# A change to a kernel

A Trainium2 kernel in raw Bass. Each change is traced through the code before it is run; then its result is given, and at the end why.

## The inputs

From the reference program:

~~~python
kernel_name = 'mk_gnn_preln_d2_gnn_r32_62fa8a'
~~~

The reference program's inputs, by name, type and shape:

~~~text
x: float32 [1250, 128]
src: int32 [20000]
dst: int32 [20000]
edge_attr_4: float32 [20000, 4]
L0_gnn_W: float32 [128, 128]
L0_gnn_b_W: float32 [128]
L0_gnn_a_src: float32 [128]
L0_gnn_a_dst: float32 [128]
L0_gnn_a_b: float32 [1]
L0_gnn_res_W: float32 [128, 128]
L0_gnn_res_b: float32 [128]
L0_gnn_Wi: float32 [384, 128]
L0_gnn_Wh_g: float32 [384, 128]
L0_gnn_bi: float32 [384]
L0_gnn_bh: float32 [384]
L1_gnn_W_edge: float32 [4, 128, 128]
L1_gnn_b_edge: float32 [4, 128]
L1_gnn_W_ih: float32 [384, 128]
L1_gnn_W_hh: float32 [384, 128]
L1_gnn_b_ih: float32 [384]
L1_gnn_b_hh: float32 [384]
~~~

## The kernel

This version passes the check below. Parts that the changes do not touch are left out, as marked.

~~~python
from contextlib import ExitStack
from collections import namedtuple
import numpy as np
import concourse.bass as bass
from concourse import mybir
ALU = mybir.AluOpType
ACT = mybir.ActivationFunctionType
AX = mybir.AxisListType
F32 = mybir.dt.float32
F16 = mybir.dt.float16
BF16 = mybir.dt.bfloat16
F8 = mybir.dt.float8e4
I32 = mybir.dt.int32
U16 = mybir.dt.uint16
P = 128
N = 1250
E = 20000
TYPES = 4
STEPS = 4
NT = -(-N // P)
NP = NT * P
LAST = N - (NT - 1) * P
ET = -(-E // P)
EFULL = E // P
EREST = E - EFULL * P
GROUP = 4
RING = 2 * GROUP
SLOW = 5
LANE_PART = 20
WIN = 64
SUB = WIN // 2
NW = NP // WIN
NS = NP // SUB
ETP = -(-ET // GROUP) * GROUP
assert ETP % LANE_PART == 0 and ETP % SLOW == 0
SLOTS = NW * ETP
CELLS = NT * WIN
HALF = CELLS // 2
CH = 256
NCH = NP // CH
BASE = 16
ROOM = 22627.0
UNIT = 512.0
LOW_NIBBLES = 0x0F0F
READY = 8
NG = (NCH + 1) // 2
SLOPE = 0.2
CEIL = 1e30
EPS = 1e-5
FAR = 1e30
LOWEST = -1e20
PAD_DST = 1 << 13
W_GAT, W_RES, W_GI, W_GH, W_IH, W_HH, W_EDGE, NWT = 0, 1, 2, 5, 8, 11, 14, 18
B_W, A_SRC, A_DST, B_RES, B_GI, B_GH, B_IH, B_HH, B_EDGE, NB = 0, 1, 2, 3, 4, 7, 10, 13, 16, 20
def build(nc, x, src, dst, attr, W, b_W, a_src, a_dst, a_b, res_W, res_b, Wi, Wh_g, bi, bh,
          W_edge, b_edge, W_ih, W_hh, b_ih, b_hh, out):
    with ExitStack() as ctx:
        def sb(name, shape, dt):
            return ctx.enter_context(nc.sbuf_tensor(name, shape, dt))
        def ps(name, shape, dt=F32):
            return ctx.enter_context(nc.psum_tensor(name, shape, dt))
        def sem(name):
            return ctx.enter_context(nc.semaphore(name))
        def sems(tag, names):
            return namedtuple("Semaphores", names)(*(sem(tag + n) for n in names.split()))
# ... lines 66 to 68 left out
        iota = sb("iota", [P, CELLS], F16)
# ... lines 70 to 82 left out
        def carve(shape, dt, size):
            lo, n = used[0], size * int(np.prod(shape))
            used[0] += n
            assert used[0] <= 2 * ETP * P
            v = store[:, lo // 2:(lo + n) // 2]
            if dt != BF16:
                v = v.bitcast(dt)
            names = "abcd"[:len(shape)]
            return v.rearrange(f"p ({' '.join(names)}) -> p {' '.join(names)}",
                               **dict(zip(names[1:], shape[1:]))) if len(shape) > 1 else v
# ... lines 93 to 117 left out
        half_hot = cell_hot[:].rearrange("p u c -> p (u c)")[:, 0:RING * HALF].rearrange("p (u c) -> p u c", u=RING)
# ... lines 119 to 123 left out
        count_sum = sb("count_sum", [P, NT], F32)
        excess = sb("excess", [P, NT * P], BF16)
# ... lines 126 to 136 left out
        absent = sb("absent", [P, NT * P], F32)
# ... lines 138 to 155 left out
        hn = sb("hn", [P, NT, P], F32)
        hT = sb("hT", [P, NP], F32)
        probT = sb("probT", [P, NP], F32)
# ... lines 159 to 163 left out
        Wh = sb("Wh", [P, NT, P + 1], F32)
        attn = sb("attn", [P, NT, P], F32)
        biasT = probT
        h1 = sb("h1", [P, NP], F32)
        edge_rows = sb("edge_rows", [P, TYPES * P], F32)
        edge_sq = sb("edge_sq", [P, TYPES], F32)
        edge_b = sb("edge_b", [P, TYPES], F32)
        edge_q = sb("edge_q", [P, 4], F32)
# ... lines 172 to 174 left out
        spread = attn[:, TYPES:2 * TYPES]
# ... lines 176 to 194 left out
        bcol = sb("bcol", [P, NB], F32)
        gb = sb("gb", [P, 2, 4], F32)
        x1 = wn[:, 0:NT]
        big = ps("big", [P, 4, 512])
        small = ps("small", [P, 4, 512])
        psA, psB, psC, psD = (small[:, q] for q in range(4))
        smallf = small[:].rearrange("p b c -> p (b c)")
        bigf = big[:].rearrange("p b c -> p (b c)")
        L = sems("ld_", "attr src dst x w0 w1 w2 w3 w4 w5 w6 bias ab out")
        C = sems("c_", "iota pads const ident ident16 free lane_no")
        S0 = sems("s0_", "chain lane_rows lanes_T lanes16 rows ranks ranks_T best best_T table fields_T fields b_diag "
                  "w_T w_sb bias_sb hn stats var rstd norm lanes "
                  "h_T h_sb b_cols proj_ps proj folded Wh_ps Wh s_ps s_rows s_flat s_dst s_lift")
        E1 = sems("e_", "sq link bound gates scale bias wide w_T w_sb spread rows_ps rows")
        K = sems("k_", "cellw taken pair slot window evac digits countT absent counted excess rowmax logit "
                 "lmax shift bent exps probs probT probsb agg denom recip attn")
        G = sems("g_", "a_ps aS gates rz z uu vv n dd ee h turn")
        T = sems("t_", "ps full hi lo")
        X = sems("x_", "ps sum stats mv var rstd norm hn hT_ps hT")
        F = sems("f_", "ps out")
        V = sems("v_", "total total_ps verdict general")
        Z = sems("z_", "start weights cells slot pair window counts sums kept biased zero nodes nodes_sb taken")
        block = ctx.enter_context(nc.Block())
        def fwin(f):
            return f.rearrange("p (i d) -> p i d", i=NT)
        def there(n):
            return not isinstance(n, int) or 0 <= n < NT
        def later(n, k=1):
            return not isinstance(n, int) or n >= k
        def edge_tiles(eng, j, ahead):
            word = eng.value_load(table[0:1, j:j + 1], min_val=0, max_val=65536 * (ETP + 1))
            first, second, tiles = eng.snap(word & 255), eng.snap((word >> 8) & 255), eng.snap(word >> 16)
            total = eng.alloc_register()
            eng.reg_mov(total, ahead + 2 * tiles)
            return (first, second, tiles, ahead), eng.snap(total, min_val=0, max_val=4 * NS * ETP)
        def sub_tile(first, k):
            return nc.s_assert_within(first + k, 0, ETP - GROUP, skip_runtime_bounds_check_because=
                                      "first is a tile of edges, and the groups from it on end within ETP")
        def slow_tile(s, J, t):
            return NT + (s * NT + J) * TYPES + t
        def slow_edges(n, half, k, u):
            return (n * 2 + half) * ETP + k * SLOW + u
        def cell_banks(layer, k):
            pair = k % 2 if layer == 1 else (0, 0, 1, 0, 1)[k]
            return ((big[:, 2], big[:, 3]), (psB, psC))[pair]
        def width(layer, c):
            return min(CH, N - c * CH) if layer == 1 else CH
        def gather_bank(s, c):
            return (psD, psA)[(NG * s + c // 2) % 2][:, c % 2 * CH:c % 2 * CH + width(1, c)]
        def nodes_bank(c):
            return big[:, c, 0:CH] if c < 2 else psA[:, 0:CH]
# ... lines 246 to 274 left out
        def _(pool):
# ... lines 276 to 292 left out
            def norm_scale():
                pool.wait_ge(S0.var, 1)
                g.tensor_tensor(rstd[:], var_e[:], power[:], ALU.pow).then_inc(S0.rstd, 1)
            pool.wait_ge(C.const, 5)
            norm_scale()
            pool.wait_ge(S0.bias_sb, 1)
            pool.wait_ge(E1.sq, 1)
            be = bcol[:, B_EDGE:B_EDGE + TYPES]
            g.tensor_tensor(edge_b[:], be, be, ALU.mult)
            g.tensor_scalar(edge_sq[:], edge_sq[:], 256.0, None, ALU.mult).then_inc(E1.link, 1)
            pool.wait_ge(E1.link, 1)
            g.tensor_tensor(edge_sq[:], edge_sq[:], edge_b[:], ALU.add).then_inc(E1.link, 1)
            pool.wait_ge(E1.link, 2)
            g.tensor_tensor(edge_q[:, 0:2], edge_sq[:, 0:2], edge_sq[:, 2:4], ALU.add).then_inc(E1.link, 1)
            pool.wait_ge(E1.link, 3)
            g.tensor_tensor(edge_q[:, 2:3], edge_q[:, 0:1], edge_q[:, 1:2], ALU.add).then_inc(E1.link, 1)
            pool.wait_ge(E1.link, 4)
            g.tensor_scalar(edge_q[:, 2:3], edge_q[:, 2:3], 1e-30, None, ALU.add).then_inc(E1.link, 1)
            pool.wait_ge(E1.link, 5)
            g.tensor_tensor(edge_q[:, 3:4], edge_q[:, 2:3], power[:, 0:1], ALU.pow).then_inc(E1.bound, 1)
            for l, (gi, gh) in enumerate(((B_GI, B_GH), (B_IH, B_HH))):
                g.tensor_tensor(gb[:, l, 0:2], bcol[:, gi:gi + 2], bcol[:, gh:gh + 2], ALU.add).then_inc(E1.gates, 1)
                g.tensor_scalar(gb[:, l, 2:3], bcol[:, gi + 2:gi + 3], 1.0, None, ALU.mult).then_inc(E1.gates, 1)
                g.tensor_scalar(gb[:, l, 3:4], bcol[:, gh + 2:gh + 3], 0.5, None, ALU.mult).then_inc(E1.gates, 1)
            pool.wait_ge(E1.gates, 6)
            g.tensor_scalar(gb[:, :, 0:2], gb[:, :, 0:2], 0.5, None, ALU.mult).then_inc(E1.gates, 1)
            pool.wait_ge(E1.scale, 1)
            g.tensor_tensor(edge_b[:], be, edge_up[:, 0:1].to_broadcast([P, TYPES]), ALU.mult).then_inc(E1.bias, 1)
            def chunk_scale(y, c):
                i = slice(2 * c, 2 * c + 2)
                pool.wait_ge(X.var, y + 1)
                g.tensor_tensor(rstd[:, i], var_e[:, i], power[:, i], ALU.pow).then_inc(X.rstd, 1)
            def slow_cells(n, J):
                pool.wait_ge(Z.window, 2 * n + 1)
                for half in range(2):
                    last = g.tensor_tensor(cell_w[:, half], fields[:, 2],
                                           base_w[:, bass.ds(2 * J + half, 1)].to_broadcast([P, ETP]), ALU.subtract)
                last.then_inc(Z.cells, 1)
            for c in range(NCH):
                chunk_scale(c, c)
            pool.wait_ge(V.general, 1)
            flag = pool.value_load(general[0:1, 0:1], min_val=0, max_val=1)
            with pool.If(flag):
# ... lines 336 to 344 left out
        def _(act):
# ... lines 346 to 366 left out
            def layernorm_relu(tiles):
                for i in tiles:
                    last = a.activation(hn[:, i], xn[:, i], ACT.Relu, bias=nmr[:, i:i + 1],
                                        scale=rstd[:, i:i + 1])
                return last
            def evac(J, half):
                act.wait_ge(K.window, 2 * J + half + 1)
                if J > 0:
                    act.wait_ge(K.digits, J)
                o = packed.rearrange("p (i d) -> p i d", i=NT)[:, :, half * WIN:(half + 1) * WIN]
                a.copy(o.rearrange("p i (b d) -> p b i d", b=2),
                       big[:, 2 * half:2 * half + 2, 0:HALF].rearrange("p b (i d) -> p b i d", d=SUB)
                       ).then_inc(K.evac, 1)
            def absences(n):
                act.wait_ge(K.countT, n + 1)
                if later(n):
                    act.wait_ge(K.exps, n)
                a.activation(absent[:], smallf[:, 0:NP], ACT.Relu, bias=far[:, 0:1], scale=-FAR).then_inc(K.absent, 1)
            def counts_out(n, total=None):
                if later(n):
                    act.wait_ge(K.probs, n)
                a.activation(count[:], smallf[:, 0:NP], ACT.Copy, accum_out=total).then_inc(K.counted, 1)
            def excesses(n):
                act.wait_ge(K.counted, n + 1)
                if n > 0:
                    act.wait_ge(K.excess, n)
                a.activation(excess[:], count[:], ACT.Relu, bias=few[:, 0:1],
                             accum_out=excess_sum[:, n:n + 1]).then_inc(K.excess, 1)
            def exponentials(n):
                act.wait_ge(K.bent, n + 1)
                act.wait_ge(K.shift, n + 1)
                if later(n):
                    act.wait_ge(K.probT, n)
                a.activation(exp_a[:], bent[:], ACT.Exp, bias=shift_col[:, 0:1]).then_inc(K.exps, 1)
            def probs_out(n):
                act.wait_ge(K.probT, n + 1)
                if later(n):
                    act.wait_ge(K.agg, n)
                a.copy(probT[:], smallf[:, 0:NP]).then_inc(K.probsb, 1)
            def attn_out(n, J):
                act.wait_ge(K.recip, n + 1)
                a.activation(attn[:, bass.ds(J, 1)].rearrange("p a d -> p (a d)"), psD[:, 0:P], ACT.Copy,
                             scale=denom_r[:, 0:1]).then_inc(K.attn, 1)
            def turn(J):
                if there(J - 1):
                    evac(J - 1, 1)
                if there(J - 3):
                    probs_out(J - 3)
                if there(J - 4):
                    attn_out(J - 4, J - 4)
                if there(J - 2):
                    exponentials(J - 2)
                if there(J):
                    evac(J, 0)
                if there(J - 1):
                    absences(J - 1)
                    counts_out(J - 1, count_sum[:, J - 1:J])
                    excesses(J - 1)
            act.wait_ge(S0.w_T, 1)
            a.copy(w_gat[:, 0:P], psA[:, 0:P])
            a.copy(wT[:, W_RES], psA[:, P:2 * P]).then_inc(S0.w_sb, 1)
            a.copy(bcol[:], psA[:, 2 * P:2 * P + NB]).then_inc(S0.bias_sb, 1)
            act.wait_ge(C.const, 5)
            act.wait_ge(S0.bias_sb, 1)
            a.activation(b_cols[:], ones[:], ACT.Copy, scale=bcol[:, B_W:B_W + 1]).then_inc(S0.b_cols, 1)
            act.wait_ge(C.ident, 1)
            a.activation(b_diag[:], ident[:], ACT.Copy, scale=bcol[:, B_W:B_W + 1]).then_inc(S0.b_diag, 1)
            act.wait_ge(S0.proj_ps, 1)
            a.copy(proj[:], psA[:, 0:4]).then_inc(S0.proj, 1)
            act.wait_ge(S0.proj, 1)
            act.wait_ge(L.ab, 16)
# ... lines 438 to 479 left out
            def attention_in(g, c):
                act.wait_ge(G.a_ps, g + 1)
                if g >= 2:
                    act.wait_ge(G.gates, g - 1)
                a.activation(aS[:, g % 2], big[:, c % 2, 0:CH], ACT.Identity,
                             bias=bcol[:, B_RES:B_RES + 1]).then_inc(G.aS, 1)
            def cell_gates(layer, g, q, k, w, first=False):
                bank_rz, bank_n = cell_banks(layer, k)
                act.wait_ge(G.gates, g + 1)
                if not first:
                    act.wait_ge(G.ee, g - 1)
                a.activation(rz[:, q, 0, 0:w], bank_rz[:, 0:w], ACT.Tanh, bias=gb[:, layer, 0:1], scale=0.5)
                a.activation(hnb[:, q, 0:w], bank_n[:, CH:CH + w], ACT.Identity, bias=gb[:, layer, 3:4],
                             scale=0.5).then_inc(G.rz, 1)
                a.activation(rz[:, q, 1, 0:w], bank_rz[:, CH:CH + w], ACT.Tanh, bias=gb[:, layer, 1:2],
                             scale=0.5).then_inc(G.z, 1)
            def cell_new(g, q, w, first=False):
                act.wait_ge(G.vv, g + 1)
                if not first:
                    act.wait_ge(G.h, g - 1)
                a.activation(nn[:, q, 0:w], vv[:, q, 0:w], ACT.Tanh).then_inc(G.n, 1)
            def first_gates(c):
                cell_gates(0, c, c % 2, c, CH, c < 2)
            def first_new(c):
                cell_new(c, c % 2, CH, c < 2)
            def second_norm(y, c):
                act.wait_ge(X.norm, y + 1)
                for i in (2 * c, 2 * c + 1):
                    last = a.activation(hn[:, i], x1[:, i], ACT.Relu, bias=nmr[:, i:i + 1], scale=rstd[:, i:i + 1])
                last.then_inc(X.hn, 1)
            def second_h(y, c):
                act.wait_ge(X.hT_ps, y + 1)
                a.copy(h1[:, c * CH:(c + 1) * CH], big[:, c % 2, 0:CH]).then_inc(X.hT, 1)
            def split_hi(s, i):
                act.wait_ge(T.full, NT * s + i + 1)
                a.copy(m16[s % 2][:, i, 0], full[:, i % 2]).then_inc(T.hi, 1)
            evac(NT - 1, 1)
            probs_out(NT - 3)
            attn_out(NT - 4, NT - 4)
            exponentials(NT - 2)
            absences(NT - 1)
            act.wait_ge(E1.gates, 7)
            attention_in(0, 0)
            counts_out(NT - 1, count_sum[:, NT - 1:NT])
            first_gates(0)
# ... lines 525 to 564 left out
            def slow_counts(n):
                act.wait_ge(Z.window, 2 * n + 3)
                o = count32.rearrange("p (i d) -> p i d", i=NT)
                for half in range(2):
                    last = a.copy(o[:, :, half * WIN:(half + 1) * WIN].rearrange("p i (b d) -> p b i d", b=2),
                                  big[:, 2 * half:2 * half + 2, 0:HALF].rearrange("p b (i d) -> p b i d", d=SUB))
                last.then_inc(Z.counts, 1)
            def step(s):
                for c in range(NCH):
                    g = NCH * (s + 1) + c
                    cell_gates(1, g, g % 2, g, width(1, c))
                    cell_new(g, g % 2, width(1, c))
                    if s < STEPS - 1:
                        for i in ((), (0, 1, 2, 3), (), (4, 5, 6, 7), (8, 9))[c]:
                            split_hi(s + 1, i)
# ... lines 580 to 617 left out
        def _(dve):
            v = nc.vector
            n = [0]
            def link(ins):
                n[0] += 1
                ins.then_inc(S0.chain, 1)
                dve.wait_ge(S0.chain, n[0])
# ... lines 625 to 668 left out
            def edge_scales():
                dve.wait_ge(E1.bound, 1)
                up, down = edge_up[:].bitcast(I32), edge_down[:, 0:1].bitcast(I32)
                link(v.tensor_scalar(edge_up[:], edge_q[:, 3:4], ROOM, None, ALU.mult))
                link(v.tensor_scalar(up, up, 23, 23, ALU.logical_shift_right, ALU.logical_shift_left))
                v.tensor_scalar(down, up, -1.0, float(263 << 23), ALU.mult, ALU.add).then_inc(E1.scale, 1)
            def window_cells(j, half):
                if j >= 2:
                    dve.wait_ge(K.pair, ends[j - 2])
                v.tensor_scalar(cell_w[:, half], fields[:, 2], -float(CELLS * j), None, ALU.add).then_inc(K.cellw, 1)
            dve.wait_ge(S0.stats, 1)
            v.tensor_scalar(var_e[:], mv[:, :, 1], EPS, None, ALU.add).then_inc(S0.var, 1)
            dve.wait_ge(S0.best_T, 1)
            dve.wait_ge(C.const, 5)
# ... lines 683 to 693 left out
            link(v.scalar_tensor_tensor(rg_n[:, 2], begin[:, :, 1], 256.0, begin[:, :, 0], ALU.mult, ALU.add))
            v.scalar_tensor_tensor(table[:], tiles_of, 65536.0, rg_n[:, 2], ALU.mult, ALU.add).then_inc(S0.table, 1)
            dve.wait_ge(S0.fields, 2)
            window_cells(0, 0)
# ... lines 698 to 704 left out
                                       lanes16[:, k:k + LANE_PART].unsqueeze(1).to_broadcast([P, P, LANE_PART]),
                                       lane_no[:], ALU.is_equal)
            last.then_inc(S0.lanes, 1)
            def one_hots(j, half, tiles_of):
                first, second, tiles, ahead = tiles_of
                dve.wait_ge(K.cellw, j + 1)
                dve.sem_inc(K.taken, 1)
                with dve.Fori(0, tiles, GROUP) as k:
                    before = dve.snap(ahead + 2 * k)
                    for b, begin in enumerate((first, second)):
                        tile = sub_tile(begin, k)
                        for u in range(0, GROUP, 2):
                            dve.wait_ge(K.slot, before + b * GROUP + u + 2)
                            for q in (u, u + 1):
                                last = v.tensor_scalar(half_hot[:, b * GROUP + q], iota[:, b * HALF:(b + 1) * HALF],
                                                       cell_w[:, half, bass.ds(tile + q, 1)],
                                                       fields[:, 1, bass.ds(tile + q, 1)],
                                                       ALU.is_equal, ALU.mult)
                            last.then_inc(K.pair, 2)
            def read_digits(n):
                dve.wait_ge(K.evac, 2 * n + 2)
                pk = packed.rearrange("p (i d) -> p i d", i=NT)
                v.tensor_scalar(nibbles[:, 0, :, n * P:(n + 1) * P], pk, LOW_NIBBLES, None, ALU.bitwise_and)
                v.tensor_scalar(nibbles[:, 1, :, n * P:(n + 1) * P], pk, 4, LOW_NIBBLES,
                                ALU.logical_shift_right, ALU.bitwise_and).then_inc(K.digits, 1)
            def row_max(n, J):
                dve.wait_ge(K.absent, n + 1)
                if not isinstance(n, int):
                    dve.sem_inc(Z.taken, 1)
                v.tensor_tensor_reduce(masked[:], s_rows[:], absent[:], 1.0, LOWEST, ALU.subtract, ALU.max,
                                       top_col[:, 0:1]).then_inc(K.rowmax, 1)
                dve.wait_ge(K.rowmax, n + 1)
                sd = s_dst[:, bass.ds(J, 1)]
                v.scalar_tensor_tensor(bent[:], masked[:], s_lift[:, bass.ds(J, 1)], s_flat[:], ALU.add,
                                       ALU.max).then_inc(K.bent, 1)
                v.scalar_tensor_tensor(logit_col[:], top_col[:], s_low[:, 0:1], sd, ALU.max, ALU.add).then_inc(K.logit, 1)
                dve.wait_ge(K.logit, n + 1)
                v.scalar_tensor_tensor(lmax_col[:], logit_col[:], SLOPE, logit_col[:], ALU.mult,
                                       ALU.max).then_inc(K.lmax, 1)
                dve.wait_ge(K.lmax, n + 1)
                if later(n):
                    dve.wait_ge(K.exps, n)
                v.scalar_tensor_tensor(shift_col[:], sd, SLOPE, lmax_col[:], ALU.mult,
                                       ALU.subtract).then_inc(K.shift, 1)
            def weigh(n):
                dve.wait_ge(K.exps, n + 1)
                dve.wait_ge(K.counted, n + 1)
                v.scalar_tensor_tensor(exp_a[:], exp_a[:], CEIL, count[:], ALU.min, ALU.mult).then_inc(K.probs, 1)
            def reciprocals(n):
                dve.wait_ge(K.agg, n + 1)
                v.tensor_scalar(denom[:], psD[:, P:P + 1], 1e-30, None, ALU.max).then_inc(K.denom, 1)
                dve.wait_ge(K.denom, n + 1)
                if later(n):
                    dve.wait_ge(K.attn, n)
                v.reciprocal(denom_r[:], denom[:]).then_inc(K.recip, 1)
            def next_range(j):
                if j < NW:
                    ranges[j], ends[j] = edge_tiles(dve, j, ends[j - 1])
            def turn(J):
                if there(J):
                    one_hots(2 * J, 0, ranges[2 * J])
                if there(J - 1):
                    read_digits(J - 1)
                if there(J + 1):
                    window_cells(2 * J + 2, 0)
                if there(J - 2):
                    weigh(J - 2)
                next_range(2 * J + 1)
                next_range(2 * J + 2)
                if there(J):
                    one_hots(2 * J + 1, 1, ranges[2 * J + 1])
                if there(J - 1):
                    row_max(J - 1, J - 1)
                if there(J + 1):
                    window_cells(2 * J + 3, 1)
                if there(J - 3):
                    reciprocals(J - 3)
            dve.wait_ge(S0.table, 1)
            dve.sem_inc(K.slot, RING)
            ranges, ends = {}, {-1: 0}
            next_range(0)
            for J in range(NT):
                turn(J)
                if J == 0:
                    dve.wait_ge(S0.s_dst, 1)
                    v.tensor_scalar(s_lift[:], s_dst[:], 1.0 - SLOPE, None, ALU.mult).then_inc(S0.s_lift, 1)
                    dve.wait_ge(S0.s_flat, 1)
                    v.tensor_reduce(s_low[:], s_rows[:], AX.X, ALU.min).then_inc(S0.s_lift, 1)
# ... lines 793 to 795 left out
            def totals():
                dve.wait_ge(K.counted, NT)
                dve.wait_ge(K.excess, NT)
                v.tensor_reduce(total[:, 0:1], count_sum[:], AX.X, ALU.add)
                v.tensor_reduce(total[:, 1:2], excess_sum[:], AX.X, ALU.add).then_inc(V.total, 1)
            def verdicts():
                dve.wait_ge(V.total_ps, 1)
                v.tensor_scalar(verdict[:, 0:1], psA[0:1, 0:1], float(E), None, ALU.not_equal)
                v.tensor_scalar(verdict[:, 1:2], psA[0:1, 1:2], 0.0, None, ALU.is_gt).then_inc(V.verdict, 1)
                dve.wait_ge(V.verdict, 1)
                v.tensor_tensor(general[:], verdict[:, 0:1], verdict[:, 1:2], ALU.max).then_inc(V.general, 1)
            def cell_front(layer, g, q, k, w, first=False):
                dve.wait_ge(G.rz, g + 1)
                if later(g):
                    dve.wait_ge(G.vv, g)
                v.scalar_tensor_tensor(uu[:, 0:w], rz[:, q, 0, 0:w], 1.0, hnb[:, q, 0:w], ALU.add,
                                       ALU.mult).then_inc(G.uu, 1)
                dve.wait_ge(G.uu, g + 1)
                if not first:
                    dve.wait_ge(G.n, g - 1)
                v.scalar_tensor_tensor(vv[:, q, 0:w], cell_banks(layer, k)[1][:, 0:w], gb[:, layer, 2:3], uu[:, 0:w],
                                       ALU.add, ALU.add).then_inc(G.vv, 1)
            def cell_back(layer, c, g, q, w):
                h = (hT, h1)[layer]
                cs = slice(c * CH, c * CH + w)
                dve.wait_ge(G.n, g + 1)
                v.tensor_tensor(dd[:, 0:w], h[:, cs], nn[:, q, 0:w], ALU.subtract).then_inc(G.dd, 1)
                dve.wait_ge(G.dd, g + 1)
                dve.wait_ge(G.z, g + 1)
                v.scalar_tensor_tensor(ee[:, 0:w], rz[:, q, 1, 0:w], 1.0, dd[:, 0:w], ALU.add,
                                       ALU.mult).then_inc(G.ee, 1)
                dve.wait_ge(G.ee, g + 1)
                v.scalar_tensor_tensor(h1[:, cs], ee[:, 0:w], 0.5, nn[:, q, 0:w], ALU.mult,
                                       ALU.add).then_inc(G.h, 1)
            def first_front(c):
                cell_front(0, c, c % 2, c, CH, c < 2)
            def first_back(c):
                cell_back(0, c, c, c % 2, CH)
            def layer_sum(y, c):
                i = slice(2 * c, 2 * c + 2)
                dve.wait_ge(X.ps, y + 1)
                v.tensor_tensor(x1[:, i], xn[:, i], nodes_bank(c).rearrange("p (i d) -> p i d", d=P),
                                ALU.add).then_inc(X.sum, 1)
                dve.wait_ge(X.sum, y + 1)
                for i in (2 * c, 2 * c + 1):
                    last = v.bn_stats(stats[:, i], x1[:, i])
                last.then_inc(X.stats, 1)
            def variances(y, c):
                dve.wait_ge(X.stats, y + 1)
                for i in (2 * c, 2 * c + 1):
                    last = v.bn_aggr(mv[:, i], stats[:, i])
                last.then_inc(X.mv, 1)
                dve.wait_ge(X.mv, y + 1)
                i = slice(2 * c, 2 * c + 2)
                v.tensor_scalar(var_e[:, i], mv[:, i, 1], EPS, None, ALU.add).then_inc(X.var, 1)
            def second_norm(y, c):
                i = slice(2 * c, 2 * c + 2)
                dve.wait_ge(X.rstd, y + 1)
                v.scalar_tensor_tensor(nmr[:, i], mv[:, i, 0], -1.0, rstd[:, i], ALU.mult, ALU.mult).then_inc(X.norm, 1)
            def features_in(s, i):
                n = NT * s + i
                dve.wait_ge(T.ps, n + 1)
                if n >= 2:
                    dve.wait_ge(T.lo, n - 1)
                v.tensor_tensor(full[:, i % 2], big[:, i % 2], edge_rows[:], ALU.add).then_inc(T.full, 1)
            def split_lo(s, i):
                dve.wait_ge(T.hi, NT * s + i + 1)
                v.tensor_tensor(m16[s % 2][:, i, 1], full[:, i % 2], m16[s % 2][:, i, 0],
                                ALU.subtract).then_inc(T.lo, 1)
            read_digits(NT - 1)
            weigh(NT - 2)
            row_max(NT - 1, NT - 1)
            reciprocals(NT - 3)
            dve.wait_ge(E1.gates, 7)
            first_front(0)
            weigh(NT - 1)
            first_back(0)
# ... lines 873 to 932 left out
            def outputs(c):
                dve.wait_ge(F.ps, c + 1)
                v.tensor_tensor(xn[:, 2 * c:2 * c + 2], x1[:, 2 * c:2 * c + 2],
                                big[:, c % 2, 0:CH].rearrange("p (i d) -> p i d", d=P), ALU.add).then_inc(F.out, 1)
            def messages_in(s, c, g):
                w = width(1, c)
                dve.wait_ge(G.a_ps, g + 1)
                dve.wait_ge(G.gates, g - 1)
                v.tensor_scalar(aS[:, g % 2, 0:w], gather_bank(s, c), edge_down[:, 0:1], None,
                                ALU.mult).then_inc(G.aS, 1)
            def step(s):
                g = NCH * (s + 1)
                def front(c):
                    cell_front(1, g + c, (g + c) % 2, g + c, width(1, c))
                def back(c):
                    cell_back(1, c, g + c, (g + c) % 2, width(1, c))
                def features(*tiles):
                    if s < STEPS - 1:
                        for i in tiles:
                            features_in(s + 1, i)
                def splits(*tiles):
                    if s < STEPS - 1:
                        for i in tiles:
                            split_lo(s + 1, i)
                def out_chunk(c):
                    if s == STEPS - 1:
                        outputs(c)
# ... lines 960 to 989 left out
            def slow_messages_in(c, g, q):
                dve.wait_ge(G.a_ps, g + 1)
                dve.wait_ge(G.gates, g - 1)
                v.scalar_tensor_tensor(aS[:, q], psA[:, 0:CH], edge_down[:, 1:2], biasT[:, c * CH:(c + 1) * CH],
                                       ALU.mult, ALU.add).then_inc(G.aS, 1)
# ... lines 995 to 1044 left out
        def _(pe):
# ... lines 1046 to 1065 left out
            def spans():
                for lo in range(0, NP, 512):
                    yield lo, min(NP, lo + 512)
# ... lines 1069 to 1100 left out
            def score_rows():
                pe.wait_ge(S0.Wh, 1)
                pe.wait_ge(S0.s_dst, 1)
                for lo, hi in spans():
                    last = mm(smallf[:, lo:hi], a_rows[:], hT[:, lo:hi], start=True, stop=True)
                last.then_inc(S0.s_ps, 1)
            def window(j, half, tiles_of):
                if later(j, 2):
                    pe.wait_ge(K.evac, j - 1)
                for b in range(2):
                    mm(big[:, 2 * half + b, 0:2], zero16[:, 0:P], zero16[:, 0:2], start=True, stop=False,
                       skip_group_check=True)
                first, second, tiles, ahead = tiles_of
                with pe.Fori(0, tiles, GROUP) as k:
                    before = pe.snap(ahead + 2 * k)
                    for b, begin in enumerate((first, second)):
                        tile = sub_tile(begin, k)
                        for u in range(0, GROUP, 2):
                            pe.wait_ge(K.pair, before + b * GROUP + u + 2)
                            for q in (u, u + 1):
                                last = mm(big[:, 2 * half + b, 0:HALF],
                                          lane_hot[:, :, bass.ds(tile + q, 1)].rearrange("p l a -> p (l a)"),
                                          half_hot[:, b * GROUP + q], start=False, stop=False, skip_group_check=True)
                            last.then_inc(K.slot, 2)
                for b in range(2):
                    last = mm(big[:, 2 * half + b, 0:2], zero16[:, 0:P], zero16[:, 0:2], start=False, stop=True,
                              skip_group_check=True)
                last.then_inc(K.window, 1)
            def count_turn(n):
                pe.wait_ge(K.digits, n + 1)
                if n >= 2:
                    pe.wait_ge(K.probsb, n - 1)
                else:
                    pe.wait_ge(S0.s_rows, 1)
                for i in range(NT):
                    for q in range(TYPES):
                        last = mm(smallf[:, i * P:(i + 1) * P], A8[:, q // 2, i, n * P:(n + 1) * P, q % 2], ident16[:],
                                  start=(q == 0), stop=(q == TYPES - 1), skip_group_check=True)
                last.then_inc(K.countT, 1)
            def prob_turn(n, counted):
                pe.wait_ge(K.probs, n + 1)
                pe.wait_ge(K.absent, counted)
                pe.wait_ge(K.counted, counted)
                for i in range(NT):
                    last = t_.transpose(smallf[:, i * P:(i + 1) * P], exp_a[:, i * P:(i + 1) * P], ident[:])
                last.then_inc(K.probT, 1)
            def aggregate(n):
                pe.wait_ge(K.probsb, n + 1)
                if later(n):
                    pe.wait_ge(K.attn, n)
                for i in range(NT):
                    last = mm(psD[:, 0:P + 1], probT[:, i * P:(i + 1) * P], Wh[:, i], start=(i == 0),
                              stop=(i == NT - 1), skip_group_check=True)
                last.then_inc(K.agg, 1)
            def edge_weights():
                pe.wait_ge(E1.wide, 1)
                for t in range(TYPES):
                    last = t_.transpose(psD[:, t * P:(t + 1) * P], wn[:, W_EDGE + t], ident[:])
                last.then_inc(E1.w_T, 1)
            def edge_biases():
                pe.wait_ge(E1.w_sb, 1)
                pe.wait_ge(E1.spread, 1)
                mm(psD, ones[:], spread.rearrange("p t o -> p (t o)"), start=True, stop=True).then_inc(E1.rows_ps, 1)
            ahead = [0]
            def next_window(j, half):
                tiles_of, ahead[0] = edge_tiles(pe, j, ahead[0])
                window(j, half, tiles_of)
            def turn(J):
                if there(J):
                    next_window(2 * J, 0)
                if J == 0:
                    score_rows()
                if there(J - 1):
                    count_turn(J - 1)
                if there(J - 3):
                    aggregate(J - 3)
                if there(J):
                    next_window(2 * J + 1, 1)
                if there(J - 2):
                    prob_turn(J - 2, min(J, NT))
            pe.wait_ge(S0.lanes, 1)
            pe.wait_ge(C.ident16, 1)
            pe.wait_ge(S0.w_sb, 4)
            for J in range(NT):
                turn(J)
                if J == 1:
                    edge_weights()
                if J == 2:
                    edge_biases()
                    pe.wait_ge(E1.rows, 1)
            def gates_h(layer, g, c, k):
                h = (hT, h1)[layer][:, c * CH:c * CH + width(layer, c)]
                wh, w = (W_GH, W_HH)[layer], width(layer, c)
                bank_rz, bank_n = cell_banks(layer, k)
                mm(bank_n[:, CH:CH + w], wT[:, wh + 2], h, start=True, stop=True, skip_group_check=True)
                mm(bank_rz[:, 0:w], wT[:, wh], h, start=True, stop=False, skip_group_check=True)
                mm(bank_rz[:, CH:CH + w], wT[:, wh + 1], h, start=False, stop=False, skip_group_check=True)
            def gates_x(layer, g, c, k, q):
                wx, w = (W_GI, W_IH)[layer], width(layer, c)
                bank_rz, bank_n = cell_banks(layer, k)
                a = aS[:, q, 0:w]
                pe.wait_ge(G.aS, g + 1)
                mm(bank_rz[:, 0:w], wT[:, wx], a, start=False, stop=True, skip_group_check=True)
                mm(bank_n[:, 0:w], wT[:, wx + 2], a, start=True, stop=True, skip_group_check=True)
                mm(bank_rz[:, CH:CH + w], wT[:, wx + 1], a, start=False, stop=True,
                   skip_group_check=True).then_inc(G.gates, 1)
            def cell_free(g):
                pe.wait_ge(G.vv, g + 1)
                pe.wait_ge(G.z, g + 1)
            def residual(c, attended):
                pe.wait_ge(K.attn, attended)
                mm(big[:, c % 2, 0:CH], wT[:, W_RES], hT[:, c * CH:(c + 1) * CH], start=True, stop=False,
                   skip_group_check=True)
                for i in range(2):
                    last = mm(big[:, c % 2, i * P:(i + 1) * P], attn[:, 2 * c + i], ident[:], start=False, stop=(i == 1),
                              skip_group_check=True)
                last.then_inc(G.a_ps, 1)
            def nodes_turn(g, c):
                pe.wait_ge(G.h, g + 1)
                for i in range(2):
                    last = t_.transpose(nodes_bank(c)[:, i * P:(i + 1) * P],
                                        h1[:, c * CH + i * P:c * CH + (i + 1) * P], ident[:])
                last.then_inc(X.ps, 1)
            def hidden_turn(y, c):
                pe.wait_ge(X.hn, y + 1)
                for i in range(2):
                    last = t_.transpose(big[:, c % 2, i * P:(i + 1) * P], hn[:, 2 * c + i], ident[:])
                last.then_inc(X.hT_ps, 1)
            def features(s, i):
                if s == 0:
                    pe.wait_ge(X.hT, i // 2 + 1)
                else:
                    pe.wait_ge(G.h, NCH * s + i // 2 + 1)
                    pe.wait_ge(T.full, NT * s + i - 1)
                mm(big[:, i % 2], h1[:, i * P:(i + 1) * P], wT[:, W_EDGE:NWT].rearrange("p t o -> p (t o)"),
                   start=True, stop=True).then_inc(T.ps, 1)
# ... lines 1237 to 1250 left out
                                      stop=(i == NT - 1 and part == 1 and t == TYPES - 1), skip_group_check=True)
                if tiles[-1] == NT - 1:
                    last.then_inc(G.a_ps, end - first)
            residual(0, 2)
            pe.wait_ge(K.evac, NW)
            gates_h(0, 0, 0, 0)
            count_turn(NT - 1)
# ... lines 1258 to 1336 left out
            def slow_count_turn(n, J):
                pe.wait_ge(Z.counts, J + 2)
                pe.wait_ge(K.probsb, n)
                for i in range(NT):
                    last = t_.transpose(smallf[:, i * P:(i + 1) * P], count32[:, i * P:(i + 1) * P], ident[:])
                last.then_inc(K.countT, 1)
            def out_turn(c, g):
                pe.wait_ge(G.h, g + 1)
                for i in range(2):
                    last = t_.transpose(big[:, c % 2, i * P:(i + 1) * P],
                                        h1[:, c * CH + i * P:c * CH + (i + 1) * P], ident[:])
                last.then_inc(F.ps, 1)
# ... lines 1349 to 1351 left out
                def next_features(*tiles):
                    if more:
                        for i in tiles:
                            features(s + 1, i)
                def cells_h(c):
                    cell_free(max(g + c - 2, NCH - 1))
                    gates_h(1, g + c, c, g + c)
                def cells_x(c):
                    gates_x(1, g + c, c, g + c, (g + c) % 2)
                def out_chunk(c):
                    if not more:
                        if c >= 2:
                            pe.wait_ge(F.out, c - 1)
                        out_turn(c, g + c)
# ... lines 1366 to 1473 left out
INPUTS = ["x", "src", "dst", "edge_attr_4", "L0_gnn_W", "L0_gnn_b_W", "L0_gnn_a_src", "L0_gnn_a_dst",
# ... lines 1475 to 1477 left out
def kernel(**inputs):
# ... lines 1479 to 1483 left out
    for name in INPUTS:
        a = np.ascontiguousarray(inputs[name])
        arrays["in_" + name] = a
        args.append(nc.dram_tensor("in_" + name, a.shape, mybir.dt.from_np(a.dtype), kind="ExternalInput").ap())
    o = nc.dram_tensor("out_0", (N, P), F32, kind="ExternalOutput").ap()
# ... lines 1489 to 1491 left out
~~~

## The check

Each version is built for the chip and then run in the instruction-level simulator with its race detector on. The run must end, and the outputs must be finite and agree with the reference within bounds. A version can fail by a data race, a semaphore race, a deadlock, NaN or inf, wrong values, a read of memory that it has not written, or a refusal by the build. The simulator fills memory that was never written with NaN and refuses most reads of bytes that still belong to an earlier tile. The race detector takes semaphore waits and drains, with what follows from them, as order. Queue order serves between TensorE's matmuls and transposes, except in the row-tile case below; on another engine it does not order a compute instruction's write after an earlier compute instruction's read, whatever the distance. It also counts as data races, when nothing orders them, two engines on one PSUM bank and 32-partition quadrant, reads included; two matmuls from different row tiles of one tiling mode into one bank and quadrant; and two Pool instructions in which different Q7 cores both read or both write the same 16 partitions, the cores being counted from each operand's start partition. A wait on an engine's compute instruction covers its earlier compute instructions. Most reads of SBUF or PSUM bytes last written under another tensor's name are refused, padding included.

## Change 1, to the kernel above

~~~diff
--- before.py
+++ after.py
@@ -165,6 +165,7 @@
         attn = sb("attn", [P, NT, P], F32)
         biasT = probT
         h1 = sb("h1", [P, NP], F32)
+        half_hots = (half_hot, h1[:].bitcast(BF16).rearrange("p (u c) -> p u c", u=RING))
         edge_rows = sb("edge_rows", [P, TYPES * P], F32)
         edge_sq = sb("edge_sq", [P, TYPES], F32)
         edge_b = sb("edge_b", [P, TYPES], F32)
@@ -205,8 +206,8 @@
         S0 = sems("s0_", "chain lane_rows lanes_T lanes16 rows ranks ranks_T best best_T table fields_T fields b_diag "
                   "w_T w_sb bias_sb hn stats var rstd norm lanes "
                   "h_T h_sb b_cols proj_ps proj folded Wh_ps Wh s_ps s_rows s_flat s_dst s_lift")
-        E1 = sems("e_", "sq link bound gates scale bias wide w_T w_sb spread rows_ps rows")
-        K = sems("k_", "cellw taken pair slot window evac digits countT absent counted excess rowmax logit "
+        E1 = sems("e_", "sq link bound scale bias wide w_T w_sb spread rows_ps rows")
+        K = sems("k_", "cellw taken pair_a pair_b slot_a slot_b window evac digits countT absent counted excess rowmax logit "
                  "lmax shift bent exps probs probT probsb agg denom recip attn")
         G = sems("g_", "a_ps aS gates rz z uu vv n dd ee h turn")
         T = sems("t_", "ps full hi lo")
@@ -219,6 +220,8 @@
             return f.rearrange("p (i d) -> p i d", i=NT)
         def there(n):
             return not isinstance(n, int) or 0 <= n < NT
+        def probs_place(n):
+            return hn[:].rearrange("p i d -> p (i d)") if isinstance(n, int) and n % 2 == 0 else probT[:]
         def later(n, k=1):
             return not isinstance(n, int) or n >= k
         def edge_tiles(eng, j, ahead):
@@ -310,12 +313,6 @@
             g.tensor_scalar(edge_q[:, 2:3], edge_q[:, 2:3], 1e-30, None, ALU.add).then_inc(E1.link, 1)
             pool.wait_ge(E1.link, 5)
             g.tensor_tensor(edge_q[:, 3:4], edge_q[:, 2:3], power[:, 0:1], ALU.pow).then_inc(E1.bound, 1)
-            for l, (gi, gh) in enumerate(((B_GI, B_GH), (B_IH, B_HH))):
-                g.tensor_tensor(gb[:, l, 0:2], bcol[:, gi:gi + 2], bcol[:, gh:gh + 2], ALU.add).then_inc(E1.gates, 1)
-                g.tensor_scalar(gb[:, l, 2:3], bcol[:, gi + 2:gi + 3], 1.0, None, ALU.mult).then_inc(E1.gates, 1)
-                g.tensor_scalar(gb[:, l, 3:4], bcol[:, gh + 2:gh + 3], 0.5, None, ALU.mult).then_inc(E1.gates, 1)
-            pool.wait_ge(E1.gates, 6)
-            g.tensor_scalar(gb[:, :, 0:2], gb[:, :, 0:2], 0.5, None, ALU.mult).then_inc(E1.gates, 1)
             pool.wait_ge(E1.scale, 1)
             g.tensor_tensor(edge_b[:], be, edge_up[:, 0:1].to_broadcast([P, TYPES]), ALU.mult).then_inc(E1.bias, 1)
             def chunk_scale(y, c):
@@ -400,9 +397,11 @@
                 a.activation(exp_a[:], bent[:], ACT.Exp, bias=shift_col[:, 0:1]).then_inc(K.exps, 1)
             def probs_out(n):
                 act.wait_ge(K.probT, n + 1)
-                if later(n):
+                if not isinstance(n, int):
                     act.wait_ge(K.agg, n)
-                a.copy(probT[:], smallf[:, 0:NP]).then_inc(K.probsb, 1)
+                elif n >= 2:
+                    act.wait_ge(K.agg, n - 1)
+                a.copy(probs_place(n), smallf[:, 0:NP]).then_inc(K.probsb, 1)
             def attn_out(n, J):
                 act.wait_ge(K.recip, n + 1)
                 a.activation(attn[:, bass.ds(J, 1)].rearrange("p a d -> p (a d)"), psD[:, 0:P], ACT.Copy,
@@ -412,15 +411,16 @@
                     evac(J - 1, 1)
                 if there(J - 3):
                     probs_out(J - 3)
+                if there(J - 2):
+                    exponentials(J - 2)
                 if there(J - 4):
                     attn_out(J - 4, J - 4)
-                if there(J - 2):
-                    exponentials(J - 2)
+                if there(J - 1):
+                    absences(J - 1)
+                    counts_out(J - 1, count_sum[:, J - 1:J])
                 if there(J):
                     evac(J, 0)
                 if there(J - 1):
-                    absences(J - 1)
-                    counts_out(J - 1, count_sum[:, J - 1:J])
                     excesses(J - 1)
             act.wait_ge(S0.w_T, 1)
             a.copy(w_gat[:, 0:P], psA[:, 0:P])
@@ -504,6 +504,7 @@
                 cell_new(c, c % 2, CH, c < 2)
             def second_norm(y, c):
                 act.wait_ge(X.norm, y + 1)
+                act.wait_ge(K.agg, NT - 1)
                 for i in (2 * c, 2 * c + 1):
                     last = a.activation(hn[:, i], x1[:, i], ACT.Relu, bias=nmr[:, i:i + 1], scale=rstd[:, i:i + 1])
                 last.then_inc(X.hn, 1)
@@ -518,7 +519,6 @@
             attn_out(NT - 4, NT - 4)
             exponentials(NT - 2)
             absences(NT - 1)
-            act.wait_ge(E1.gates, 7)
             attention_in(0, 0)
             counts_out(NT - 1, count_sum[:, NT - 1:NT])
             first_gates(0)
@@ -674,7 +674,7 @@
                 v.tensor_scalar(down, up, -1.0, float(263 << 23), ALU.mult, ALU.add).then_inc(E1.scale, 1)
             def window_cells(j, half):
                 if j >= 2:
-                    dve.wait_ge(K.pair, ends[j - 2])
+                    dve.wait_ge((K.pair_a, K.pair_b)[half], ends[j - 2])
                 v.tensor_scalar(cell_w[:, half], fields[:, 2], -float(CELLS * j), None, ALU.add).then_inc(K.cellw, 1)
             dve.wait_ge(S0.stats, 1)
             v.tensor_scalar(var_e[:], mv[:, :, 1], EPS, None, ALU.add).then_inc(S0.var, 1)
@@ -705,8 +705,16 @@
                                        lanes16[:, k:k + LANE_PART].unsqueeze(1).to_broadcast([P, P, LANE_PART]),
                                        lane_no[:], ALU.is_equal)
             last.then_inc(S0.lanes, 1)
+            def gate_biases():
+                dve.wait_ge(S0.bias_sb, 1)
+                for l, (gi, gh) in enumerate(((B_GI, B_GH), (B_IH, B_HH))):
+                    link(v.tensor_tensor(gb[:, l, 0:2], bcol[:, gi:gi + 2], bcol[:, gh:gh + 2], ALU.add))
+                    v.tensor_scalar(gb[:, l, 0:2], gb[:, l, 0:2], 0.5, None, ALU.mult)
+                    v.tensor_copy(gb[:, l, 2:3], bcol[:, gi + 2:gi + 3])
+                    link(v.tensor_scalar(gb[:, l, 3:4], bcol[:, gh + 2:gh + 3], 0.5, None, ALU.mult))
             def one_hots(j, half, tiles_of):
                 first, second, tiles, ahead = tiles_of
+                slot, pair = ((K.slot_a, K.pair_a), (K.slot_b, K.pair_b))[half]
                 dve.wait_ge(K.cellw, j + 1)
                 dve.sem_inc(K.taken, 1)
                 with dve.Fori(0, tiles, GROUP) as k:
@@ -714,13 +722,13 @@
                     for b, begin in enumerate((first, second)):
                         tile = sub_tile(begin, k)
                         for u in range(0, GROUP, 2):
-                            dve.wait_ge(K.slot, before + b * GROUP + u + 2)
+                            dve.wait_ge(slot, before + b * GROUP + u + 2)
                             for q in (u, u + 1):
-                                last = v.tensor_scalar(half_hot[:, b * GROUP + q], iota[:, b * HALF:(b + 1) * HALF],
+                                last = v.tensor_scalar(half_hots[half][:, b * GROUP + q], iota[:, b * HALF:(b + 1) * HALF],
                                                        cell_w[:, half, bass.ds(tile + q, 1)],
                                                        fields[:, 1, bass.ds(tile + q, 1)],
                                                        ALU.is_equal, ALU.mult)
-                            last.then_inc(K.pair, 2)
+                            last.then_inc(pair, 2)
             def read_digits(n):
                 dve.wait_ge(K.evac, 2 * n + 2)
                 pk = packed.rearrange("p (i d) -> p i d", i=NT)
@@ -759,33 +767,33 @@
                 v.reciprocal(denom_r[:], denom[:]).then_inc(K.recip, 1)
             def next_range(j):
                 if j < NW:
-                    ranges[j], ends[j] = edge_tiles(dve, j, ends[j - 1])
+                    ranges[j], ends[j] = edge_tiles(dve, j, ends[j - 2])
             def turn(J):
+                if there(J - 1):
+                    read_digits(J - 1)
                 if there(J):
                     one_hots(2 * J, 0, ranges[2 * J])
-                if there(J - 1):
-                    read_digits(J - 1)
                 if there(J + 1):
                     window_cells(2 * J + 2, 0)
+                if there(J - 4):
+                    reciprocals(J - 4)
                 if there(J - 2):
                     weigh(J - 2)
                 next_range(2 * J + 1)
                 next_range(2 * J + 2)
                 if there(J):
                     one_hots(2 * J + 1, 1, ranges[2 * J + 1])
+                if there(J + 1):
+                    window_cells(2 * J + 3, 1)
                 if there(J - 1):
                     row_max(J - 1, J - 1)
-                if there(J + 1):
-                    window_cells(2 * J + 3, 1)
-                if there(J - 3):
-                    reciprocals(J - 3)
             dve.wait_ge(S0.table, 1)
-            dve.sem_inc(K.slot, RING)
-            ranges, ends = {}, {-1: 0}
+            ranges, ends = {}, {-2: 0, -1: 0}
             next_range(0)
             for J in range(NT):
                 turn(J)
                 if J == 0:
+                    gate_biases()
                     dve.wait_ge(S0.s_dst, 1)
                     v.tensor_scalar(s_lift[:], s_dst[:], 1.0 - SLOPE, None, ALU.mult).then_inc(S0.s_lift, 1)
                     dve.wait_ge(S0.s_flat, 1)
@@ -863,10 +871,10 @@
                 v.tensor_tensor(m16[s % 2][:, i, 1], full[:, i % 2], m16[s % 2][:, i, 0],
                                 ALU.subtract).then_inc(T.lo, 1)
             read_digits(NT - 1)
+            reciprocals(NT - 4)
             weigh(NT - 2)
             row_max(NT - 1, NT - 1)
             reciprocals(NT - 3)
-            dve.wait_ge(E1.gates, 7)
             first_front(0)
             weigh(NT - 1)
             first_back(0)
@@ -1111,17 +1119,18 @@
                     mm(big[:, 2 * half + b, 0:2], zero16[:, 0:P], zero16[:, 0:2], start=True, stop=False,
                        skip_group_check=True)
                 first, second, tiles, ahead = tiles_of
+                slot, pair = ((K.slot_a, K.pair_a), (K.slot_b, K.pair_b))[half]
                 with pe.Fori(0, tiles, GROUP) as k:
                     before = pe.snap(ahead + 2 * k)
                     for b, begin in enumerate((first, second)):
                         tile = sub_tile(begin, k)
                         for u in range(0, GROUP, 2):
-                            pe.wait_ge(K.pair, before + b * GROUP + u + 2)
+                            pe.wait_ge(pair, before + b * GROUP + u + 2)
                             for q in (u, u + 1):
                                 last = mm(big[:, 2 * half + b, 0:HALF],
                                           lane_hot[:, :, bass.ds(tile + q, 1)].rearrange("p l a -> p (l a)"),
-                                          half_hot[:, b * GROUP + q], start=False, stop=False, skip_group_check=True)
-                            last.then_inc(K.slot, 2)
+                                          half_hots[half][:, b * GROUP + q], start=False, stop=False, skip_group_check=True)
+                            last.then_inc(slot, 2)
                 for b in range(2):
                     last = mm(big[:, 2 * half + b, 0:2], zero16[:, 0:P], zero16[:, 0:2], start=False, stop=True,
                               skip_group_check=True)
@@ -1149,7 +1158,7 @@
                 if later(n):
                     pe.wait_ge(K.attn, n)
                 for i in range(NT):
-                    last = mm(psD[:, 0:P + 1], probT[:, i * P:(i + 1) * P], Wh[:, i], start=(i == 0),
+                    last = mm(psD[:, 0:P + 1], probs_place(n)[:, i * P:(i + 1) * P], Wh[:, i], start=(i == 0),
                               stop=(i == NT - 1), skip_group_check=True)
                 last.then_inc(K.agg, 1)
             def edge_weights():
@@ -1161,26 +1170,28 @@
                 pe.wait_ge(E1.w_sb, 1)
                 pe.wait_ge(E1.spread, 1)
                 mm(psD, ones[:], spread.rearrange("p t o -> p (t o)"), start=True, stop=True).then_inc(E1.rows_ps, 1)
-            ahead = [0]
+            ahead = [0, 0]
             def next_window(j, half):
-                tiles_of, ahead[0] = edge_tiles(pe, j, ahead[0])
+                tiles_of, ahead[half] = edge_tiles(pe, j, ahead[half])
                 window(j, half, tiles_of)
             def turn(J):
+                if there(J - 1):
+                    count_turn(J - 1)
                 if there(J):
                     next_window(2 * J, 0)
                 if J == 0:
                     score_rows()
-                if there(J - 1):
-                    count_turn(J - 1)
-                if there(J - 3):
-                    aggregate(J - 3)
                 if there(J):
                     next_window(2 * J + 1, 1)
                 if there(J - 2):
                     prob_turn(J - 2, min(J, NT))
+                if there(J - 3):
+                    aggregate(J - 3)
             pe.wait_ge(S0.lanes, 1)
             pe.wait_ge(C.ident16, 1)
             pe.wait_ge(S0.w_sb, 4)
+            pe.sem_inc(K.slot_a, RING)
+            pe.sem_inc(K.slot_b, RING)
             for J in range(NT):
                 turn(J)
                 if J == 1:
~~~

### Trace

**Step 1. Hunks in order.**
- `half_hots`: adds a bf16 view of `h1` as a second one-hot ring.
- Semaphores: `E1.gates` removed; `K.pair` and `K.slot` split into `_a` and `_b`.
- `probs_place(n)`: `hn` for even integer n, otherwise `probT`.
- Pool: the writes of `gb` are removed.
- ACT: `probs_out` changes its destination and its `K.agg` wait. `turn` moves `exponentials` ahead of `attn_out`, and `absences`/`counts_out` ahead of `evac(J, 0)`. `second_norm` waits on `K.agg`. The `E1.gates` wait goes.
- DVE: `window_cells` and `one_hots` use per-half semaphores. `gate_biases` is new, `ends[j - 2]` replaces `ends[j - 1]`, `turn` is reordered, and the tail gains `reciprocals(NT - 4)`.
- PE: `window` and `aggregate` use the new views; `ahead` is kept per half. `turn` is reordered, and the initial slot credit moves here.

**Step 2. Ring shape and counts.** NT = 10, NP = 1280, HALF = 320, RING = 8. `h1` holds 1280 fp32, which is 2560 bf16 = 8 × 320, so the view fits. Half 0, first trip: before = 0, DVE waits `slot_a` ≥ 2 and the credit is 8. Second trip: before = 8, and the wait for 10 needs two consumed matmuls, which frees entries 0 and 1. PE waits `pair_a` ≥ 2, 4, 6, 8. With `ends` = {-2: 0, -1: 0}, windows 0 and 1 both start at 0, matching `ahead = [0, 0]`; window 2 continues from `ends[0]`. `window_cells(2J+3, 1)` needs `ends[2J+1]`, which `next_range(2 * J + 1)` set earlier in that turn. The counts agree.

**Step 3. Does the credit race with the matmul increments?** `pe.sem_inc(K.slot_a, RING)` precedes every window on PE. A window matmul needs a pair, and a pair needs slot ≥ 2, which only the credit can supply first. The order is causal.

**Step 4. `h1` as fp32 later.** `first_back(0)` on DVE writes it after `G.n`. That follows ACT's wait on `G.gates`, a PE matmul issued after all twenty windows. The name is unchanged, so no foreign-name read arises.

**Step 5. `gb`.** In `gate_biases` the first `link` separates the add from the in-place scaling, and the last `link` of each layer covers the earlier instructions. DVE's own reads are ordered. ACT reads `gb` in `first_gates(0)`, after `exponentials(8)` waited `K.bent` ≥ 9, which `row_max(8)` raised after `gate_biases`. The removed `E1.gates` waits are replaced there.

**Step 6. `hn` and `probT` alternation.** `probs_out(2)` waits `K.agg` ≥ 1, so `aggregate(0)` has read `hn`. `probs_out(3)` waits 2, covering `aggregate(1)` on `probT`. The last even n is 8, and `second_norm` waits `K.agg` ≥ 9. The first overwrite of `hn` follows `K.probT`. Whether the tail places `aggregate(8)` before `hidden_turn(0, 0)` lies in omitted lines.

**Step 7. Does the reordered steady state deadlock?** Take turn 5.
- ACT `evac(4, 1)` needs window 10, finished in PE turn 4. DVE `read_digits(4)` then gives digits 5, and PE `count_turn(4)` also needs probsb ≥ 3, from `probs_out(2)` in ACT turn 5, whose transpose ran in PE turn 4.
- ACT `exponentials(3)` needs bent 4, from DVE turn 4. `attn_out(1)` needs recip 2, from `reciprocals(1)` in DVE turn 5, needing agg 2 from PE turn 4.
- `absences(4)` needs countT 5, and `counts_out(4)` needs probs 4 from `weigh(3)`.
- PE `prob_turn(3, 5)` then has its three values, and `aggregate(2)` has probsb 3 and attn 2.

Every wait points backwards.

**Step 8. Same-engine write after read on ACT.** `counts_out(n)` overwrites `count`, which `excesses(n-1)` read. It waits `K.probs` ≥ n. `weigh(n-1)` waited `K.exps` ≥ n, and that exponential was issued after `excesses(n-1)`. The chain holds in the new order. `absent` is protected by `act.wait_ge(K.exps, n)`.

**Step 9. What else did the old ACT order protect?** Before the change, `evac(J, 0)` stood ahead of `absences(J-1)` and `counts_out(J-1)`. PE's wait `K.counted` ≥ J in `prob_turn(J - 2, min(J, NT))` therefore also covered `evac(J, 0)`. Now `counts_out(J-1)` comes first and that cover is gone. Inside the loop this does no harm: `window(2J+2)` carries its own `pe.wait_ge(K.evac, j - 1)`, that is ≥ 2J+1. The last turn has no such successor.

**Step 10. After J = 9 on PE.** The tail is `residual(0, 2)` and only then `pe.wait_ge(K.evac, NW)`. `residual` waits `K.attn` ≥ 2 and writes `big[:, 0, 0:256]` with `start=True`. `evac(9, 0)` on ACT reads `big[:, 0:2, 0:320]`, the same bytes of bank 0, and raises `K.evac` to 19. Does any PE wait cover it?
- `count_turn(8)`: digits ≥ 9, from evac 18; probsb ≥ 7, from `probs_out(6)`, ahead of `evac(9, 0)` in ACT turn 9.
- Window 18 waits evac ≥ 17, window 19 waits evac ≥ 18. Their pairs come from DVE, which has waited at most evac ≥ 18.
- `prob_turn(7, 9)`: probs ≥ 8 follows exps 8; absent ≥ 9 and counted ≥ 9 now precede `evac(9, 0)`.
- `aggregate(6)`: probsb ≥ 7 and attn ≥ 6, both earlier in ACT turn 9.

None covers it. `evac(9, 0)` needs `K.window` ≥ 19, so it can start as PE works on window 19, but nothing makes PE await its end. The first wait that would, `K.evac` ≥ 20, stands after the residual.

**Step 11. Nature of the conflict.** It is a PE write against an ACT read on the same bytes, bank and quadrants. The Trainium skill's PSUM page says that TensorE and another engine on one bank and quadrant collide, unarbitrated, so a semaphore is required. The detector judges by waits, so a lucky time gap does not excuse it.

**Step 12. Remaining places.** DVE's tail `reciprocals(6)` has agg 7 from PE turn 9 and feeds `attn_out(6)`. `psD` is guarded by `K.attn` before each `aggregate`. The omitted gather and step bodies cannot be judged.

**Step 13. Weighing.** Counts, views and the steady state hold. The reordering of ACT's turn removed the only order between `evac(9, 0)` and `residual(0, 2)`, on every schedule and for any input. A possible tail deadlock around `K.agg` rests on unseen lines and ranks lower. The forecast is a data race on PSUM bank 0.

Verdict before the run: it fails with a data race (chance of passing: 5 in 100).

### Result

The version failed with a data race.

~~~text
PsumBankConflict: PSUM bank conflict (core 0): PE WRITE(big) and the earlier Activation READ(big) both use PSUM bank 0, partitions 0-31, and nothing orders them: the earlier instruction is Activation instruction #125 and engine PE is only synchronized with Activation instructions through #124.
Prior Instruction I-488 : ACT TensorCopy wait:S[k_digits]>=9 out=[dt.uint16@digit_words_set:[[2560, 128], [32, 2], [128, 10], [1, 32]]] in=[dt.float32@big_set:[[2048, 128], [512, 2], [1, 320]]]  update:S[k_evac]++1
Current Instruction I-9114 :  PE Matmult wait:S[k_attn]>=2 out=[dt.float32@big_set:[[2048, 128], [1, 256]]] in=[dt.float32@hT_set:[[1280, 128], [1, 256]], dt.float32@wT_set+128:[[2304, 128], [1, 128]]] start_tensor_calc=True stop_tensor_calc=False tile_size=(128, 128) tile_position=(0, 0) 
~~~

## Trying a fix

Steps 9 to 11 found this: Activation instruction #125 is `evac(9, 0)` (I-488), the Matmult I-9114 is the first of `residual(0, 2)`, and PE is synchronized only through #124. The residual needs `K.evac` ≥ 19, so `NW - 1`; ACT's new order stays.

~~~diff
--- before.py
+++ after.py
@@ -1263,4 +1263,5 @@
                 if tiles[-1] == NT - 1:
                     last.then_inc(G.a_ps, end - first)
+            pe.wait_ge(K.evac, NW - 1)
             residual(0, 2)
             pe.wait_ge(K.evac, NW)
~~~

The nineteenth increment of `K.evac` comes from `evac(9, 0)`, so the wait covers its read of banks 0 and 1. It cannot deadlock: that copy needs only `K.window` ≥ 19 and `K.digits` ≥ 9, both raised before PE's tail. The twentieth increment follows on ACT, so it does not race. The remaining risk is a second fault in the left-out tail, around `aggregate(8)` and the `K.agg` wait of `second_norm`. Chance of passing: 85 in 100.

The patched version passed the check.

The run confirms that the race is gone and that no second fault showed in the left-out tail on this input; the patched version was not run on a chip. The patch cures the fault without extra order: `evac(9, 1)` reads banks 2 and 3 and stays under the later wait. The overlap of `residual(0, 2)` with `evac(9, 0)` that it rules out is the fault itself. The copy needs more than the two counts named above: on ACT it also stands behind `counts_out(8)`, for which PE has already waited in `prob_turn(7, 9)`, so the new wait still cannot deadlock. The general path was not tested by itself.

## Why change 1 failed

The check counts two engines on one PSUM bank and quadrant as a data race when nothing orders them, reads included. The Trainium skill's PSUM page says that the hardware does not arbitrate a TensorE write and a ScalarE read there: an overlap raises an error, and the read mostly returns wrong data. The two also share bytes, so a residual that came first would overwrite counts that `evac(9, 0)` still has to read.

Before the change, `evac(J, 0)` was issued ahead of `counts_out(J - 1, ...)`, and ahead of `absences(J - 1)`, so the waits on `K.counted` and on `K.absent` in `prob_turn` each covered it too; the reordering took both covers away.

The trace in hindsight. Steps 9 and 10 decided it: the old cover through `K.counted`, then the list of PE waits, none of which reaches the nineteenth evacuation. They hold on a recount.

Step 12 is false in "`psD` is guarded by `K.attn` before each `aggregate`": `if later(n)` skips that wait for n = 0. There PE has `pe.wait_ge(E1.rows, 1)` at J == 2. The verdict did not rest on it.

The tail doubt in steps 6 and 13, about `K.agg` and omitted lines, was left open. The patched version ends in the simulator with those lines unchanged, so no deadlock arises there in the run made.

To carry over. When instructions on one engine are reordered, list every wait elsewhere that covered the moved instruction only because it was issued earlier, and check the last loop trip, where the next trip's own wait no longer stands in for it.
